# A change to a kernel

A Trainium2 kernel in raw Bass. Each change is traced through the code before it is run; then its result is given, and at the end why.

## The inputs

The reference program's inputs, by name, type and shape:

~~~text
x: float32 [32, 128, 128]
ctx_1024: float32 [32, 128, 128]
L0_attn_W_q: float32 [128, 128]
L0_attn_W_k: float32 [128, 128]
L0_attn_W_v: float32 [128, 128]
L0_attn_W_o: float32 [128, 128]
L0_attn_W_down_kv: float32 [128, 32]
L0_attn_W_up_k: float32 [32, 128]
L0_attn_W_up_v: float32 [32, 128]
L0_xattn_Wv: float32 [128, 128]
L0_xattn_bv: float32 [128]
L0_xattn_Wo: float32 [128, 128]
L0_xattn_bo: float32 [128]
L0_ffn_ln_g: float32 [128]
L0_ffn_ln_b: float32 [128]
L0_ffn_router_w: float32 [128, 8]
L0_ffn_eg: float32 [8, 128]
L0_ffn_eb: float32 [8, 128]
L0_ffn_W1: float32 [8, 128, 512]
L0_ffn_b1: float32 [8, 512]
L0_ffn_W2: float32 [8, 128, 512]
L0_ffn_b2: float32 [8, 512]
L0_ffn_Wo: float32 [8, 512, 128]
L0_ffn_bo: float32 [8, 128]
~~~

## The kernel

This version passes the check below. Parts that the changes do not touch are left out, as marked.

~~~python
from contextlib import ExitStack
import concourse.bass as bass
from concourse import mybir
F32 = mybir.dt.float32
I32 = mybir.dt.int32
U32 = mybir.dt.uint32
ALU = mybir.AluOpType
ACT = mybir.ActivationFunctionType
AX = mybir.AxisListType
P = 128
EPS = 1e-5
LAMBDA = 0.01
NEG = -3.0e38
def decoder_layer(nc, x, ctx_in, W_q, W_k, W_v, W_o, W_down, W_upk, W_upv, xWv, xbv, xWo, xbo,
                  ln_g, ln_b, router, eg, eb, W1, b1, W2, b2, Wo, bo, out):
    B, S, D = x.shape
    assert S == P and D == P
    H = 16
    HD = D // H
    DL = W_down.shape[1]
    HALF = H // 2
    E, _, HID = W1.shape
    CH = HID // P
    GH = 32 // HD
    GRP = H // GH
    SCALE = float(D) ** -0.5
    TILE = 2 * P
# ... lines 28 to 34 stand in the diff
    LATE = FULLS - FULL
    kind = [2] * (FULL + LATE - 2 * (E - 1)) + [2, 2, 1] * (E - 1)
    assert len(kind) == TILES and sum(kind) * P == 2 * N + (E - 1) * P
# ... lines 38 to 44 stand in the diff
    with ExitStack() as es:
        def sb(name, shape, dt=F32):
            return es.enter_context(nc.sbuf_tensor(name, shape, dt))
        def sem(name):
            return es.enter_context(nc.semaphore(name))
        xall = sb("xall", [P, B, D])
        call = sb("call", [P, B, D])
        xhat = sb("xhat", [P, B, RW])
# ... lines 53 to 55 left out
        ident = sb("ident", [P, P])
# ... lines 57 to 68 left out
        mhalf = sb("mhalf", [P, 4])
        eps_col = sb("eps_col", [P, 4])
# ... lines 71 to 102 left out
        top = sb("top", [P, B, E])
# ... lines 104 to 111 left out
        fill = sb("fill", [P, 2, RW])
        thr = sb("thr", [P, 2 * MAXT]); tile_no = sb("tile_no", [P, TILES])
        iota_i = sb("iota_i", [P, B + 2 + 2 * E + 2 * MAXT + TILES], I32)
        ps_s = es.enter_context(nc.psum_tensor("ps_s", [P, 2, 4, S], F32))
        ps_t = es.enter_context(nc.psum_tensor("ps_t", [P, 2, 512], F32))
        ps_a = es.enter_context(nc.psum_tensor("ps_a", [P, 512], F32))
        ps_m = es.enter_context(nc.psum_tensor("ps_m", [P, 3, 4, P], F32))
# ... lines 119 to 134 left out
        mixed = sem("mixed"); decayq = [sem(f"decayed{i}") for i in range(4)]
        sums_inv = sem("sums_inv"); attT_ready = sem("attT_ready"); projected = sem("projected")
        stat1 = sem("stat1"); mean1 = sem("mean1"); eps1 = sem("eps1"); rstd1 = sem("rstd1"); x1_ready = sem("x1_ready"); x1b_ready = sem("x1b_ready")
        c_trans = sem("c_trans"); cT_ready = sem("cT_ready"); vp_done = sem("vp_done"); vpT_ready = sem("vpT_ready")
        gram = sem("gram"); gm_ready = sem("gm_ready"); gmax_ready = sem("gmax_ready"); gexp = sem("gexp")
        ginv = sem("ginv"); gA_ready = sem("gA_ready")
        o_done = sem("o_done"); oT_ready = sem("oT_ready"); x_out = sem("x_out")
        stat2 = sem("stat2"); mean2 = sem("mean2"); eps2 = sem("eps2"); nm_ready = sem("nm_ready"); nm1_ready = sem("nm1_ready"); gained = sem("gained"); scaled = sem("scaled"); rstd2 = sem("rstd2"); x2_ready = sem("x2_ready")
        xc_ready = sem("xc_ready"); xf_ready = sem("xf_ready")
        stat4 = sem("stat4"); mean4 = sem("mean4"); eps4 = sem("eps4"); rstd4 = sem("rstd4"); xhat_ready = sem("xhat_ready")
        f_trans = sem("f_trans"); fT_ready = sem("fT_ready"); routed = sem("routed")
# ... lines 146 to 152 stand in the diff
        def ever(b):
            return 0 <= b < B
# ... lines 155 to 170 stand in the diff
        mine = sb("mine", [P, 2]); dest = sb("dest", [P, TILES, 2], U32)
        prt = sb("prt", [P, 3, PRM]); bot = sb("bot", [P, 3, D])
        xg = sb("xg", [P, 2, TILE])
        x2c = sb("x2c", [P, CH, TILE]); sil = sb("sil", [P, CH, TILE]); hid = sb("hid", [P, 2, CH, TILE])
        yt = sb("yt", [P, 2, 2, D])
        w_in = [sem("w_in0"), sem("w_in1")]; wo_in = [sem("wo_in0"), sem("wo_in1")]; s_in = [sem("s_in0"), sem("s_in1")]
        p_in = sem("p_in"); b_in = sem("b_in"); s_trans = sem("s_trans"); xg_ready = sem("xg_ready")
        up = sem("up"); biased = sem("biased"); clipped = sem("clipped"); silued = sem("silued")
        gated = sem("gated"); hid_ready = sem("hid_ready"); down = sem("down"); y_sum = sem("y_sum")
# ... lines 180 to 195 stand in the diff
        ps_x1 = [t[:, 2:4, :].rearrange("p a b -> p (a b)") for t in banks]
        def ps_y(n):
            return ps_m[:, 1 if n < MIXED else n % 2, 0:2, :].rearrange("p a b -> p (a b)")
# ... lines 199 to 205 left out
        def has(i, lag):
            return 0 <= i - lag < TILES
        with nc.Block() as block:
            @block.sync
            def _(sp):
# ... lines 211 to 220 left out
                sp.dma_start(offset_row[:, :], ln_b.rearrange("(a n) -> a n", a=1).to_broadcast([P, D])).then_inc(ld_p, 16)
                sp.dma_start(router_w[:, :], router).then_inc(ld_p, 16)
                def spread_keys(b):
# ... lines 224 to 229 left out
                    before(sp, scored, 2 * (b - 3) + 2)
# ... lines 231 to 245 stand in the diff
                    if i + 2 == 0:
                        sp.wait_ge(scattered, 32 * EARLY)
                    if i + 2 == FULL:
                        sp.wait_ge(rt_tab, 4)
                        sp.wait_ge(scattered, 32 * B)
# ... lines 251 to 255 left out
                    if has(i, 0):
                        down_one = expert(i)
                    if has(i, -2):
# ... lines 259 to 264 stand in the diff
                    if has(i, -1):
# ... lines 266 to 269 left out
                        sp.dma_start(w1t[:, q, :], W1[up_one].rearrange("a d h -> (a d) h")).then_inc(w_in[q], 16)
# ... lines 271 to 283 stand in the diff
                sp.wait_ge(stored, 16 * B // 2)
            @block.gpsimd
            def _(pool):
                pool.memset(ident[:, :], 0.0).then_inc(cst, 1)
                pool.wait_ge(cst, 1)
                pool.affine_select(out=ident[:, :], in_=ident[:, :], compare_op=ALU.not_equal, fill=1.0,
                                   base=0, pattern=[[-1, P]], channel_multiplier=1).then_inc(cst, 1)
                pool.iota(setup[:, 7, :].bitcast(I32), pattern=[[-1, P]], base=0, channel_multiplier=1).then_inc(cst, 1)
                pool.memset(blkneg[:, :, :], 0.0).then_inc(cst, 1)
                pool.wait_ge(cst, 4)
                pool.affine_select(out=blkneg[:, :, :], in_=blkneg[:, :, :], compare_op=ALU.is_ge, fill=NEG,
                                   base=0, pattern=[[-HD, H], [0, HD]], channel_multiplier=1).then_inc(cst, 1)
                pool.wait_ge(cst, 5)
                pool.affine_select(out=blkneg[:, :, :], in_=blkneg[:, :, :], compare_op=ALU.is_ge, fill=NEG,
                                   base=HD - 1, pattern=[[HD, H], [0, HD]], channel_multiplier=-1).then_inc(cst, 1)
                pool.memset(mhalf[:, :], -0.5).then_inc(cst, 1)
                pool.memset(eps_col[:, :], EPS).then_inc(cst, 1)
                pool.memset(shift2[:, 0:1], EPS).then_inc(cst, 1)
                pool.memset(shift2[:, 1:2], EPS * EPS / (1.0 + EPS)).then_inc(cst, 1)
# ... lines 303 to 311 stand in the diff
                c = B + 2 + 2 * E
                pool.iota(iota_i[:, c:c + 2 * MAXT], pattern=[[P, 2 * MAXT]], base=0, channel_multiplier=0).then_inc(rcst, 1)
                pool.iota(iota_i[:, c + 2 * MAXT:c + 2 * MAXT + TILES], pattern=[[1, TILES]], base=0,
                          channel_multiplier=0).then_inc(rcst, 1)
                pool.wait_ge(rcst, 8)
                pool.affine_select(out=earlier[:, :], in_=ones[:, :], compare_op=ALU.is_ge, fill=0.0,
                                   base=-1, pattern=[[1, P]], channel_multiplier=-1).then_inc(rcst, 1)
# ... lines 319 to 324 stand in the diff
                pool.memset(line[:, :, :, 0:1], 0.0)
                pool.memset(line[:, 0, :, E + 1:E + 2], 2.0 * E * N)
                pool.memset(line[:, 1, :, E + 1:E + 2], float((E - 1) * N)).then_inc(line_ends, 1)
                pool.tensor_copy(cum[:, :], iota_i[:, B + 2 + E:B + 2 + 2 * E]).then_inc(rcst, 1)
                pool.tensor_copy(thr[:, :], iota_i[:, c:c + 2 * MAXT]).then_inc(rcst, 1)
                pool.tensor_copy(tile_no[:, :], iota_i[:, c + 2 * MAXT:c + 2 * MAXT + TILES]).then_inc(rcst, 1)
                pool.wait_ge(rcst, 16)
# ... lines 332 to 380 left out
                def count(b):
                    pool.wait_ge(ranked, b + 1)
                    pool.wait_ge(both_ready, b + 1)
                    pool.tensor_tensor(cum[:, :], cum[:, :], both[:, :], ALU.add).then_inc(cum_ready, 1)
                def place(b):
                    pool.wait_ge(row_ready, b + 1)
                    pool.tensor_copy(pos[:, b, :], row_f[:, b % 2, :]).then_inc(pos_ready, 1)
                def scatter(b):
                    if b == 0:
                        pool.wait_ge(filled, 16 * E)
                    if b == EARLY:
                        pool.wait_ge(scattered, 32 * EARLY)
# ... lines 393 to 401 stand in the diff
                    if has(i, -1):
                        n = i + 1
                        if n == 0:
                            pool.wait_ge(rt_tab, 1)
                            pool.wait_ge(ld_e, 16 * (3 + 2 * CH))
                        if n == FULL:
                            pool.wait_ge(rt_tab, 3)
# ... lines 409 to 412 left out
                        before(pool, y_sum, n - 2)
# ... lines 414 to 427 stand in the diff
                    if (i, place_) == (0, 2): place(B - 6); scatter(B - 6)
                    if (i, place_) == (1, 1): rstd1_of(B - 1)
                    if (i, place_) == (1, 2): rstd4_of(B - 3); biased_sum(B - 1)
                    if (i, place_) == (2, 0): rstd2_of(B - 2); count(B - 5)
# ... lines 432 to 434 left out
                    if (i, place_) == (5, 0): rstd2_of(B - 1); count(B - 4)
                    if (i, place_) == (5, 1): router_rows(B - 1)
                    if (i, place_) == (5, 2): place(B - 4); scatter(B - 4); choices(B - 3); tag(B - 3)
# ... lines 438 to 448 stand in the diff
                    if ever(s - 6): tag(s - 6)
# ... lines 450 to 458 left out
                    if s == -1:
                        pool.wait_ge(k_spread[0], 16)
# ... lines 461 to 466 stand in the diff
                            pool.dma_start(params[:, :, 1:2], eb.rearrange("e (p a) -> p e a", a=1)).then_inc(ld_e, 16)
# ... lines 468 to 472 left out
                        pool.dma_start(bo_rows[:, :, :],
                                       bo.rearrange("(a e) d -> a e d", a=1).to_broadcast([P, E, D])).then_inc(ld_e, 16)
# ... lines 475 to 486 stand in the diff
                pe.wait_ge(cst, 2)
                pe.wait_ge(su_v, 1)
                pe.transpose(m0a, setup[:, 0, :], ident[:, :]).then_inc(su_p, 1)
                pe.wait_ge(su_a, 1)
                pe.matmul(ps_m[0:DL, 0, 0, :], setup[:, 4, 0:DL], setup[:, 1, :], start=True, stop=True).then_inc(su_p, 1)
# ... lines 492 to 597 left out
                def score(b, pair):
# ... lines 599 to 606 left out
                    for i in range(2):
                        rows = slice(32 * (2 * pair + i), 32 * (2 * pair + i) + 32)
# ... lines 609 to 674 left out
                def rows(n):
# ... lines 676 to 717 left out
                for s in range(first_step, B + 1):
# ... lines 719 to 742 left out
                    if ever(s - 1): mix_sums(s - 1)
# ... lines 744 to 758 stand in the diff
                    return act.activation(out, in_, ACT.Copy)
# ... lines 760 to 814 left out
                def copy_v(b):
# ... lines 816 to 818 left out
                    rows = vpad[:, b % 2, :].rearrange("p (r w) -> p r w", r=GRP)[:, :, 0:GH * 32]
# ... lines 820 to 826 left out
                def exp_heads(b):
                    slot = 2 * (b % 2)
                    act.wait_ge(maxed0, b + 1)
                    for h in range(HALF):
                        done = act.activation(sc[:, slot, h, :], sc[:, slot, h, :], ACT.Exp, bias=rowmax[:, slot, h:h + 1])
# ... lines 832 to 846 left out
                def norm4(b):
                    act.wait_ge(xf_ready, b + 1)
                    act.wait_ge(nm_ready, b + 1)
                    act.activation(xhat[:, b, 0:D], xf[:, b % 2, :], ACT.Identity, bias=nm4[:, 0:1],
                                   scale=rs4[:, 0:1]).then_inc(xhat_ready, 1)
                def copy_p(b, i):
                    act.wait_ge(p_trans[i], b + 1)
                    before(act, mixed, b)
                    copy(pT[:, i, :], ps_t[:, i % 2, :]).then_inc(pT_ready[i], 1)
                def gram_exp(b):
# ... lines 857 to 876 stand in the diff
                        before(act, silued, 2 * (i - 1) + c // 2 + 1)
                    w = P * kind[i]
                    act.activation(x2c[:, c, 0:w], ps_x2[c][:, 0:w], ACT.Identity,
                                   bias=prt[:, i % 3, 2 + CH + c:3 + CH + c]).then_inc(biased, 1)
                def silu(i, h):
                    act.wait_ge(clipped, 2 * i + h + 1)
                    before(act, gated, CH * (i - 1) + 2 * h + 2)
                    w = P * kind[i]
                    act.activation(sil[:, 2 * h:2 * h + 2, 0:w], x2c[:, 2 * h:2 * h + 2, 0:w], ACT.Silu).then_inc(silued, 1)
# ... lines 886 to 892 stand in the diff
                    if (i, place) == (1, 3): norm1(B - 1)
# ... lines 894 to 900 stand in the diff
                    if (i, place) == (6, 1): copy_f(B - 2)
# ... lines 902 to 910 stand in the diff
                    if has(i, 1):
                        silu(i - 1, 1)
# ... lines 913 to 929 stand in the diff
# ... lines 930 to 940 left out
# ... lines 941 to 952 stand in the diff
# ... lines 953 to 956 left out
                dve.tensor_copy(gm[:, :], setup[:, 7, :].bitcast(I32)).then_inc(su_v, 1)
# ... lines 958 to 960 left out
                dve.memset(pick[:, :].rearrange("p (r w) -> p r w", r=GRP)[:, :, 0:HD], 1.0).then_inc(picked, 1)
# ... lines 962 to 1029 left out
                def centred(b):
                    dve.wait_ge(mean2, b + 1)
                    if b == 0:
                        dve.wait_ge(ld_p, 16 * 5)
                        dve.tensor_scalar(gain_row[:, :], gain_row[:, :], (1.0 + EPS) ** -0.5, None, ALU.mult).then_inc(gained, 1)
                        dve.wait_ge(gained, 1)
                    before(dve, xf_ready, b - 1)
                    dve.scalar_tensor_tensor(out=xc[:, b % 2, :], in0=m2a, scalar=mv2[:, 0:1], in1=gain_row[:, :],
                                             op0=ALU.subtract, op1=ALU.mult).then_inc(xc_ready, 1)
                def norm2(b):
                    dve.wait_ge(rstd2, b + 1)
                    dve.tensor_scalar(xall[:, b, :], m2a, mv2[:, 0:1], rs2[:, 0:1],
                                      ALU.subtract, ALU.mult).then_inc(x2_ready, 1)
                def stats4(b):
                    dve.wait_ge(xf_ready, b + 1)
                    before(dve, mean4, b)
                    dve.bn_stats(st4[:, :], xf[:, b % 2, :]).then_inc(stat4, 1)
                def aggr4(b):
                    dve.wait_ge(stat4, b + 1)
                    before(dve, nm_ready, b)
                    dve.bn_aggr(mv4[:, :], st4[:, :]).then_inc(mean4, 1)
                def shift4(b):
                    dve.wait_ge(rstd4, b + 1)
                    before(dve, xhat_ready, b)
                    dve.scalar_tensor_tensor(out=nm4[:, :], in0=mv4[:, 0:1], scalar=-1.0, in1=rs4[:, :],
                                             op0=ALU.mult, op1=ALU.mult).then_inc(nm_ready, 1)
# ... lines 1056 to 1078 left out
                def row_of(b):
                    dve.wait_ge(rank_read, b + 1)
                    before(dve, pos_ready, b - 1)
                    dve.tensor_reduce(row_f[:, b % 2, :], rnk[:, b % 2, :, :], AX.X, ALU.add).then_inc(row_ready, 1)
                count = [0]
                def link(ins):
                    count[0] += 1
                    ins.then_inc(rt, 1)
                    dve.wait_ge(rt, count[0])
# ... lines 1088 to 1099 left out
                def early_experts():
# ... lines 1101 to 1104 left out
                    dve.tensor_copy(texp[:, 0:FULL], ecol[0:1, 0:FULL]).then_inc(rt_tab, 1)
                def early_steps():
                    link(dve.tensor_scalar(lowest[:, :], base[:, :], -float(TILE), None, ALU.mult))
                    link(dve.scalar_tensor_tensor(out=lowest[:, :], in0=iota_e[:, :], scalar=float(N), in1=lowest[:, :],
                                                  op0=ALU.mult, op1=ALU.add))
# ... lines 1110 to 1121 stand in the diff
                REST = TILES - FULL
                def late_counts():
                    dve.wait_ge(rt_cnt, 1)
                    dve.wait_ge(line_ends, 1)
# ... lines 1126 to 1155 left out
                def late_starts():
# ... lines 1157 to 1162 left out
                    link(dve.scalar_tensor_tensor(out=line[:, 0, 1, 1:E + 1], in0=lowest[:, :], scalar=float(P),
                                                  in1=row0[:, :], op0=ALU.mult, op1=ALU.add))
                def late_steps():
                    link(dve.tensor_tensor(rise[:, :, :, :], line[:, :, :, 1:E + 2], line[:, :, :, 0:E + 1], ALU.subtract))
# ... lines 1167 to 1190 stand in the diff
                    dve.tensor_scalar(two, two, 20.0, -20.0,
                                      ALU.min, ALU.max).then_inc(clipped, 1)
                def gate(i, h, par):
# ... lines 1194 to 1196 left out
                    for c in (2 * h, 2 * h + 1):
                        dve.scalar_tensor_tensor(out=hid[:, par, c, 0:w], in0=ps_x1[c][:, 0:w],
                                                 scalar=prt[:, i % 3, 2 + c:3 + c], in1=sil[:, c, 0:w], op0=ALU.add, op1=ALU.mult).then_inc(gated, 1)
# ... lines 1200 to 1202 left out
                def sum_y(i, par):
# ... lines 1204 to 1207 left out
                    dve.tensor_tensor(yt[:, par, 0:a, :], ps_y(i)[:, 0:a * D].rearrange("p (a d) -> p a d", a=a),
                                      bot[:, i % 3, :].unsqueeze(1).to_broadcast([P, a, D]), ALU.add).then_inc(y_sum, 1)
                    dve.wait_ge(y_sum, i + 1)
                    dve.tensor_scalar(yt[:, par, 0:a, :], yt[:, par, 0:a, :], 1e4, -1e4,
                                      ALU.min, ALU.max).then_inc(y_ready, 1)
                def take_rows(n):
# ... lines 1214 to 1216 left out
                    before(dve, up, CH * (n - 1))
# ... lines 1218 to 1242 stand in the diff
                    if (i, place) == (6, 3): own_rank(B - 3)
                    if (i, place) == (7, 1): row_of(B - 3); best(B - 2); best_index(B - 2); one_hot(B - 2); shift4(B - 1)
                    if (i, place) == (7, 4): own_rank(B - 2)
                    if (i, place) == (8, 1): row_of(B - 2)
# ... lines 1247 to 1253 stand in the diff
                    if (i, place) == (11, 3): late_starts()
# ... lines 1255 to 1275 left out
                for s in range(first_step, B):
# ... lines 1277 to 1280 left out
                    if ever(s - 4): aggr4(s - 4)
                    if ever(s - 2): gram_inv(s - 2)
# ... lines 1283 to 1288 stand in the diff
                    if ever(s + 2): decayed_scores(s + 2, 0)
# ... lines 1290 to 1303 left out
                    if s - 7 == EARLY: early_rows()
                    if ever(s + 2): decayed_scores(s + 2, 3)
                    if ever(s - 1) and s < B - 1: masked_gram(s - 1)
# ... lines 1307 to 1328 stand in the diff
        'L0_ffn_W2', 'L0_ffn_b2', 'L0_ffn_Wo', 'L0_ffn_bo']
_OUTS = [((32, 128, 128), 'float32')]
def kernel(**inputs):
# ... lines 1332 to 1346 left out
    got = tuple(r.results[0][f"out_{i}_dram"] for i in range(len(_OUTS)))
    return got[0]
~~~

## The check

Each version is built for the chip and then run in the instruction-level simulator with its race detector on. The run must end, and the outputs must be finite and agree with the reference within bounds. A version can fail by a data race, a semaphore race, a deadlock, NaN or inf, wrong values, a read of memory that it has not written, or a refusal by the build. The simulator fills memory that was never written with NaN and refuses most reads of bytes that still belong to an earlier tile. The race detector takes semaphore waits and drains, with what follows from them, as order. Queue order serves between TensorE's matmuls and transposes, except in the row-tile case below; on another engine it does not order a compute instruction's write after an earlier compute instruction's read, whatever the distance. It also counts as data races, when nothing orders them, two engines on one PSUM bank and 32-partition quadrant, reads included; two matmuls from different row tiles of one tiling mode into one bank and quadrant; and two Pool instructions in which different Q7 cores both read or both write the same 16 partitions, the cores being counted from each operand's start partition. A wait on an engine's compute instruction covers its earlier compute instructions. Most reads of SBUF or PSUM bytes last written under another tensor's name are refused, padding included.

## Change 1, to the kernel above

~~~diff
--- before.py
+++ after.py
@@ -28,7 +28,7 @@
     N = B * S
     TILES = 2 * N // TILE + E - 1
     MAXT = N // TILE
-    RW = D + 2
+    RW = D + 4
     EARLY = B - 9
     FULL = (2 * P * EARLY - E * (TILE - 1)) // TILE
     FULLS = 2 * N // TILE
@@ -38,7 +38,7 @@
     entry = [(0 if kind[n] == 2 else FULLS) + kind[:n].count(kind[n]) for n in range(TILES)]
     PRM = 2 + 2 * CH
     xs_dram = nc.dram_tensor("expert_in", [E * N, RW], F32)
-    ys_dram = nc.dram_tensor("expert_out", [2 * N + TILE, D], F32)
+    ys_dram = nc.dram_tensor("token_sum", [N + TILE, D], F32)
     KIMG_H = HD * GH * S + S
     KIMG = H * KIMG_H
     kimg = nc.dram_tensor("key_image", [2, KIMG], F32)
@@ -146,7 +146,7 @@
         top_ready = sem("top_ready"); logits_read = sem("logits_read"); oh_ready = sem("oh_ready")
         both_ready = sem("both_ready"); ranked = sem("ranked"); cum_ready = sem("cum_ready")
         rank_read = sem("rank_read"); row_ready = sem("row_ready"); pos_ready = sem("pos_ready"); tagged = sem("tagged")
-        line_ends = sem("line_ends"); eps5 = sem("eps5"); picked = sem("picked")
+        line_ends = sem("line_ends"); row_nos = sem("row_nos"); eps5 = sem("eps5"); picked = sem("picked")
         def before(eng, s, v):
             if v > 0:
                 eng.wait_ge(s, v)
@@ -155,16 +155,17 @@
         def upto(eng, s, b):
             before(eng, s, min(b, B - 1) + 1)
         first_step = -2
-        gate1 = sb("gate1", [P, B]); gate2 = sb("gate2", [P, B])
+        gsum2 = sb("gsum2", [P, 2]); weight = sb("weight", [P, TILES, 2])
+        no_row = sb("no_row", [P, 2, 2]); spare = sb("spare", [P, 2, 2]); no_row_i = sb("no_row_i", [P, 2, 2], I32); shared = sb("shared", [P, TILES])
         cnt = sb("cnt", [P, E]); need = sb("need", [P, E, 2 * MAXT])
         ntiles = sb("ntiles", [P, E]); used = sb("used", [P, E]); tile_end = sb("tile_end", [P, E]); base = sb("base", [P, E])
         lowest = sb("lowest", [P, E])
         halved = sb("halved", [P, 2, E]); over = sb("over", [P, E]); row0 = sb("row0", [P, E])
         fbase = sb("fbase", [P, E + 1]); hbase = sb("hbase", [P, E + 1])
         line = sb("line", [P, 2, 2, E + 2]); rise = sb("rise", [P, 2, 2, E + 1])
-        begun = sb("begun", [P, TILES, E + 1]); work = sb("work", [1, 2, TILES, E + 1])
+        begun = sb("begun", [P, TILES, E + 1]); work = sb("work", [P, 2, TILES, E + 1])
         ecol = sb("ecol", [P, TILES]); texp = sb("texp", [1, TILES], I32)
-        srow_f = sb("srow_f", [1, 2, TILES]); srow = sb("srow", [1, TILES], I32)
+        srow_f = sb("srow_f", [P, 2, TILES]); srow = sb("srow", [1, TILES], I32)
         rt = sem("rt"); rt_gap = sem("rt_gap"); rt_exp = sem("rt_exp"); rt_cnt = sem("rt_cnt"); rt_tab = sem("rt_tab")
         w1t = sb("w1t", [P, 2, HID]); w2t = sb("w2t", [P, 2, HID]); wot = sb("wot", [P, 2, CH, D])
         xst = sb("xst", [P, 2, 2, RW])
@@ -180,16 +181,12 @@
         y_ready = sem("y_ready"); y_out = sem("y_out")
         own = sem("own"); aimed = sem("aimed")
         LOADS = [(0, 2), (2, 2)] + [(t, 4) for t in range(4, B, 4)]
-        g12 = sb("g12", [P, 2, B, D])
         st5 = sb("st5", [P, B, 6]); mv5 = sb("mv5", [P, B, 2]); rs5 = sb("rs5", [P, B]); nm5 = sb("nm5", [P, B])
         got = [sem(f"got{i}") for i in range(len(LOADS))]; stored = sem("stored")
-        gates_ready = sem("gates_ready"); spread = sem("spread"); summed = sem("summed")
+        weighed = sem("weighed"); weighed0 = sem("weighed0"); weighed1 = sem("weighed1"); y_gated = sem("y_gated")
+        kept = sem("kept"); dumped = sem("dumped"); gate_exp = sem("gate_exp"); gate_ready = sem("gate_ready")
         stat5 = sem("stat5"); mean5 = sem("mean5"); rstd5 = sem("rstd5")
         nm5_ready = sem("nm5_ready"); fin_ready = sem("fin_ready")
-        diag = [call[:, :, :], xhat[:, :, 0:D]]
-        def sum_bank(t):
-            return (ps_s[:, 0, 0, :], ps_s[:, 1, 0, :], ps_t[:, 0, 0:D], ps_t[:, 1, 0:D], ps_a[:, 0:D],
-                    ps_m[:, 0, 0, :], ps_m[:, 1, 0, :], ps_m[:, 2, 0, :])[t % 8]
         MIXED = 8
         banks = [ps_s[:, 0], ps_s[:, 1]] + [ps_t[:, k, :].rearrange("p (a b) -> p a b", a=4) for k in (1, 0)]
         ps_x2 = [t[:, 0:2, :].rearrange("p a b -> p (a b)") for t in banks]
@@ -231,15 +228,24 @@
                     sp.dma_start(kbd[:, b % 3, :, :].rearrange("p j s -> p (j s)"),
                                  bass.AP(img.tensor, img.offset, [[GH * KIMG_H, P // 32], [GH * S, 32], [1, GH * S]])
                                  ).then_inc(k_spread[b % 2], 16)
+                def keep(b):
+                    if b == EARLY:
+                        sp.wait_ge(kept, 16 * EARLY)
+                    sp.wait_ge(x2_ready, b + 1)
+                    sp.dma_start(ys_dram[0:N, :].rearrange("(p b) d -> p b d", p=P)[:, b, :], xall[:, b, :]).then_inc(kept, 16)
                 sp.wait_ge(k_clear, 32)
                 for b in range(B):
                     spread_keys(b)
+                    if ever(b - 5):
+                        keep(b - 5)
                     if b == 1:
                         sp.dma_start(call[:, 0:4, :], ctx_in[0:4].rearrange("b s d -> s b d")).then_inc(ld_c, 16)
                     if b % 4 == 2 and b + 2 < B:
                         n = b + 2
                         sp.dma_start(xall[:, n:n + 4, :], x[n:n + 4].rearrange("b s d -> s b d")).then_inc(ld_x, 16)
                         sp.dma_start(call[:, n:n + 4, :], ctx_in[n:n + 4].rearrange("b s d -> s b d")).then_inc(ld_c, 16)
+                for b in range(B - 5, B - 2):
+                    keep(b)
                 def expert(n):
                     return bass.ds(sp.value_load(texp[0:1, entry[n]:entry[n] + 1], min_val=0, max_val=E - 1), 1)
                 def step(i, par):
@@ -259,6 +265,7 @@
                         n = i + 2
                         before(sp, s_trans, n - 1)
                         before(sp, aimed, n - 1)
+                        before(sp, weighed, n - 1)
                         sp.dma_start(xst[:, par, 0:kind[n], :],
                                      xs_dram[bass.ds(first, P * kind[n]), :].rearrange("(p a) d -> p a d", a=kind[n])
                                      ).then_inc(s_in[par], 16)
@@ -271,13 +278,16 @@
                     if has(i, 0):
                         before(sp, down, CH * (i - 1))
                         sp.dma_start(wot[:, par, :, :], Wo[down_one].rearrange("a (c p) d -> (a p) c d", c=CH)).then_inc(wo_in[par], 16)
+                    if i == 5:
+                        keep(B - 2)
+                    if i == 8:
+                        keep(B - 1)
                 sp.wait_ge(rt_tab, 2)
                 tiles(step, -2, TILES - 1)
                 sp.wait_ge(y_out, outs(TILES))
                 for i, (t, n) in enumerate(LOADS):
-                    sp.dma_start(g12[:, :, t:t + n, :],
-                                 ys_dram[0:2 * N, :].rearrange("(k p b) d -> p k b d", k=2, p=P)[:, :, t:t + n, :]
-                                 ).then_inc(got[i], 16)
+                    sp.dma_start(xall[:, t:t + n, :],
+                                 ys_dram[0:N, :].rearrange("(p b) d -> p b d", p=P)[:, t:t + n, :]).then_inc(got[i], 16)
                 for t in range(0, B, 2):
                     sp.wait_ge(fin_ready, t + 2)
                     sp.dma_start(out[t:t + 2].rearrange("b s d -> s b d"), xall[:, t:t + 2, :]).then_inc(stored, 16)
@@ -303,9 +313,9 @@
                 pool.wait_ge(cst, 10)
                 pool.memset(ones[:, :], 1.0).then_inc(rcst, 1)
                 pool.memset(fill[:, :, :], 0.0).then_inc(rcst, 1)
-                pool.iota(iota_i[:, 0:B], pattern=[[1, B]], base=N, channel_multiplier=B).then_inc(rcst, 1)
+                pool.iota(iota_i[:, 0:B], pattern=[[1, B]], base=0, channel_multiplier=B).then_inc(rcst, 1)
                 c = B
-                pool.iota(iota_i[:, c:c + 2], pattern=[[1, 2]], base=2 * N, channel_multiplier=2).then_inc(rcst, 1)
+                pool.iota(iota_i[:, c:c + 2], pattern=[[1, 2]], base=N, channel_multiplier=2).then_inc(rcst, 1)
                 pool.iota(iota_i[:, c + 2:c + 2 + E], pattern=[[1, E]], base=0, channel_multiplier=0).then_inc(rcst, 1)
                 pool.iota(iota_i[:, c + 2 + E:c + 2 + 2 * E], pattern=[[N // P, E]], base=0,
                           channel_multiplier=0).then_inc(rcst, 1)
@@ -319,6 +329,12 @@
                 pool.tensor_copy(xhat[:, :, D], iota_i[:, 0:B]).then_inc(rcst, 1)
                 pool.tensor_copy(fill[:, :, D], iota_i[:, B:B + 2]).then_inc(rcst, 1)
                 pool.memset(fill[:, :, D + 1], -1.0).then_inc(rcst, 1)
+                pool.iota(no_row_i[:, 0, :], pattern=[[1, 2]], base=N, channel_multiplier=1).then_inc(row_nos, 1)
+                pool.iota(no_row_i[:, 1, :], pattern=[[1, 2]], base=N, channel_multiplier=2).then_inc(row_nos, 1)
+                pool.wait_ge(row_nos, 2)
+                pool.tensor_copy(spare[:, :, :], no_row_i[:, :, :]).then_inc(row_nos, 1)
+                pool.wait_ge(row_nos, 3)
+                pool.tensor_scalar(no_row[:, :, :], spare[:, :, :], -float(N), None, ALU.add).then_inc(row_nos, 1)
                 pool.tensor_copy(iota_e[:, :], iota_i[:, B + 2:B + 2 + E]).then_inc(rcst, 1)
                 pool.memset(fbase[:, 0:1], 0.0)
                 pool.memset(hbase[:, 0:1], 0.0)
@@ -393,9 +409,19 @@
                     pool.wait_ge(pos_ready, b + 1)
                     pool.wait_ge(xhat_ready, b + 1)
                     pool.wait_ge(tagged, b + 1)
+                    pool.wait_ge(gate_ready, b + 1)
                     for k in range(2):
                         pool.indirect_dma_start(xs_dram[:, :], bass.IndirectOffsetOnAxis(ap=pos[:, b, k:k + 1], axis=0),
                                                 xhat[:, b, :], None).then_inc(scattered, 16)
+                def weigh(n):
+                    a, rows = kind[n], xst[:, n % 2, 0:kind[n], :]
+                    pool.wait_ge(s_in[n % 2], 8 * (n - n % 2) + 16)
+                    pool.tensor_tensor(weight[:, n, 0:a], rows[:, :, D + 1], ecol[:, entry[n]:entry[n] + 1].to_broadcast([P, a]),
+                                       ALU.is_equal).then_inc(weighed0, 1)
+                    pool.wait_ge(weighed0, n + 1)
+                    pool.tensor_tensor(weight[:, n, 0:a], weight[:, n, 0:a], rows[:, :, D + 2], ALU.max).then_inc(weighed1, 1)
+                    pool.wait_ge(weighed1, n + 1)
+                    pool.tensor_tensor(weight[:, n, 0:a], weight[:, n, 0:a], rows[:, :, D + 3], ALU.mult).then_inc(weighed, 1)
                 def expert_step(i):
                     par = i % 2
                     beside(i, 0)
@@ -414,14 +440,21 @@
                         pool.tensor_copy(bot[:, n % 3, :],
                                          bo_rows[:, bass.ds(e, 1), :].rearrange("p a n -> p (a n)")).then_inc(b_in, 1)
                     beside(i, 1)
+                    if has(i, -1):
+                        weigh(i + 1)
                     if has(i, 2):
                         n = i - 2
-                        pool.wait_ge(y_ready, n + 1)
+                        pool.wait_ge(y_gated, n + 1)
                         pool.wait_ge(aimed, n + 1)
+                        if n == 0:
+                            pool.wait_ge(dumped, 16)
+                            pool.wait_ge(kept, 16 * EARLY)
+                        if n == FULL:
+                            pool.wait_ge(kept, 16 * B)
                         before(pool, y_out, outs(n))
                         for a in range(kind[n]):
                             pool.indirect_dma_start(ys_dram[:, :], bass.IndirectOffsetOnAxis(ap=dest[:, n, a:a + 1], axis=0),
-                                                    yt[:, par, a, :], None).then_inc(y_out, 16)
+                                                    yt[:, par, a, :], None, compute_op=ALU.add).then_inc(y_out, 16)
                     beside(i, 2)
                 def beside(i, place_):
                     if (i, place_) == (0, 1): rstd4_of(B - 4); choices(B - 5); tag(B - 5)
@@ -438,11 +471,12 @@
                     if (i, place_) == (6, 1): rstd4_of(B - 1)
                     if (i, place_) == (6, 2): count(B - 3)
                     if (i, place_) == (7, 1): choices(B - 2); tag(B - 2); place(B - 3)
-                    if (i, place_) == (7, 2): scatter(B - 3); count(B - 2)
+                    if (i, place_) == (7, 2): count(B - 2)
                     if (i, place_) == (8, 1): choices(B - 1); tag(B - 1); place(B - 2)
-                    if (i, place_) == (8, 2): scatter(B - 2)
                     if (i, place_) == (9, 0): count(B - 1)
-                    if (i, place_) == (9, 2): place(B - 1); scatter(B - 1)
+                    if (i, place_) == (9, 1): scatter(B - 3)
+                    if (i, place_) == (9, 2): place(B - 1); scatter(B - 2)
+                    if (i, place_) == (10, 2): scatter(B - 1)
                 for s in range(first_step, B + 1):
                     if s == B: expert_step(-1)
                     if ever(s - 7): place(s - 7)
@@ -461,6 +495,7 @@
                         for e in range(E):
                             pool.dma_start(xs_dram[e * N:e * N + TILE, :].rearrange("(p a) d -> p a d", a=2),
                                            fill[:, :, :]).then_inc(filled, 16)
+                        pool.dma_start(ys_dram[N:N + TILE, :].rearrange("(p a) d -> p a d", a=2), fill[:, :, 0:D]).then_inc(dumped, 16)
                     if s == 0:
                         with nc.allow_non_contiguous_dma(reason="parameters of one element per partition, once"):
                             pool.dma_start(params[:, :, 0:1], eg.rearrange("e (p a) -> p e a", a=1)).then_inc(ld_e, 16)
@@ -475,12 +510,12 @@
                 for i in range(TILES + 2):
                     expert_step(i)
                 pool.wait_ge(y_out, outs(TILES))
-                for u in range(B // 2):
-                    two = slice(2 * u, 2 * u + 2)
-                    pool.wait_ge(mean5, 2 * u + 2)
-                    pool.tensor_tensor(rs5[:, two], mv5[:, two, 1], eps_col[:, 0:2], ALU.add).then_inc(eps5, 1)
+                for u in range(B // 4):
+                    four = slice(4 * u, 4 * u + 4)
+                    pool.wait_ge(mean5, 4 * u + 4)
+                    pool.tensor_tensor(rs5[:, four], mv5[:, four, 1], eps_col[:, 0:4], ALU.add).then_inc(eps5, 1)
                     pool.wait_ge(eps5, u + 1)
-                    pool.tensor_tensor(rs5[:, two], rs5[:, two], mhalf[:, 0:2], ALU.pow).then_inc(rstd5, 1)
+                    pool.tensor_tensor(rs5[:, four], rs5[:, four], mhalf[:, 0:4], ALU.pow).then_inc(rstd5, 1)
             @block.tensor
             def _(pe):
                 pe.wait_ge(ld_k, 16 * 5)
@@ -744,15 +779,6 @@
                     if ever(s): trans_p(s, 0)
                 for i in range(TILES + 1):
                     expert_step(i)
-                pe.wait_ge(y_sum, TILES)
-                pe.wait_ge(spread, 1)
-                for i, (t0, n) in enumerate(LOADS):
-                    pe.wait_ge(got[i], 16)
-                    for t in range(t0, t0 + n):
-                        before(pe, fin_ready, t - 7)
-                        pe.matmul(sum_bank(t), ident[:, :], xall[:, t, :], start=True, stop=False)
-                        pe.matmul(sum_bank(t), diag[0][:, t, :], g12[:, 0, t, :], start=False, stop=False)
-                        pe.matmul(sum_bank(t), diag[1][:, t, :], g12[:, 1, t, :], start=False, stop=True).then_inc(summed, 1)
             @block.scalar
             def _(act):
                 def copy(out, in_):
@@ -857,20 +883,17 @@
                     act.wait_ge(gmax_ready, b + 1)
                     before(act, gA_ready, b)
                     act.activation(gex[:, :], gm[:, :], ACT.Exp, bias=gmax[:, 0:1], accum_out=gsum[:, 0:1]).then_inc(gexp, 1)
-                def diagonals(k):
-                    if k == 0:
-                        act.wait_ge(gates_ready, 1)
-                        act.wait_ge(scattered, 32 * B)
-                        act.wait_ge(gram, B)
-                        act.wait_ge(c_trans, B)
-                    for m in range(3 * k, min(3 * k + 3, 2 * B)):
-                        done = act.activation(diag[m % 2][:, m // 2, :], ident[:, :], ACT.Copy,
-                                              scale=(gate1, gate2)[m % 2][:, m // 2:m // 2 + 1])
-                        if m == 2 * B - 1:
-                            done.then_inc(spread, 1)
-                def gate_exp():
-                    act.wait_ge(rt_gap, 1)
-                    act.activation(gate2[:, :], gate1[:, :], ACT.Exp).then_inc(rt_exp, 1)
+                def gates(b):
+                    act.wait_ge(top_ready, b + 1)
+                    before(act, gate_ready, b - 1)
+                    act.activation(xhat[:, b, D + 2:D + 4], top[:, b, 0:2], ACT.Exp, scale=-1.0, bias=top[:, b, 1:2],
+                                   accum_out=gsum2[:, b % 2:b % 2 + 1]).then_inc(gate_exp, 1)
+                def gate_rows(i):
+                    act.wait_ge(y_ready, i + 1)
+                    act.wait_ge(weighed, i + 1)
+                    for a in range(kind[i]):
+                        done = act.activation(yt[:, i % 2, a, :], yt[:, i % 2, a, :], ACT.Copy, scale=weight[:, i, a:a + 1])
+                    done.then_inc(y_gated, 1)
                 def bias(i, c, par):
                     act.wait_ge(up, CH * i + c + 1)
                     if c % 2 == 0:
@@ -886,7 +909,7 @@
                 def beside(i, place):
                     if (i, place) == (0, 1): norm4(B - 5); copy_f(B - 5); copy_c(B - 2)
                     if (i, place) == (0, 2): copy_vp(B - 2)
-                    if (i, place) == (0, 3): gram_exp(B - 2)
+                    if (i, place) == (0, 3): gram_exp(B - 2); gates(B - 5)
                     if (i, place) == (0, 4): second_weights(B - 2)
                     if (i, place) == (1, 1): norm4(B - 4)
                     if (i, place) == (1, 2): copy_o(B - 2)
@@ -894,7 +917,7 @@
                     if (i, place) == (2, 1): copy_f(B - 4); copy_c(B - 1)
                     if (i, place) == (2, 2): copy_vp(B - 1)
                     if (i, place) == (3, 1): norm4(B - 3)
-                    if (i, place) == (3, 2): gram_exp(B - 1)
+                    if (i, place) == (3, 2): gram_exp(B - 1); gates(B - 4)
                     if (i, place) == (3, 4): second_weights(B - 1)
                     if (i, place) == (4, 1): copy_o(B - 1)
                     if (i, place) == (5, 1): copy_f(B - 3)
@@ -902,9 +925,10 @@
                     if (i, place) == (6, 2): norm4(B - 2)
                     if (i, place) == (7, 1): copy_f(B - 1)
                     if (i, place) == (8, 1): norm4(B - 1)
+                    if (i, place) == (8, 4): gates(B - 3); gates(B - 2)
+                    if (i, place) == (9, 1): gates(B - 1)
                 def expert_step(i):
                     par = i % 2
-                    if i == 11: gate_exp()
                     if has(i, 0):
                         act.wait_ge(p_in, i + 1)
                         bias(i, 0, par)
@@ -913,17 +937,18 @@
                     beside(i, 1)
                     if has(i, 0):
                         bias(i, 1, par)
-                        if i >= FULL:
-                            diagonals(i - FULL)
                         beside(i, 2)
                         bias(i, 2, par)
                         silu(i, 0)
                         beside(i, 3)
                         bias(i, 3, par)
                         beside(i, 4)
+                    if has(i, 2):
+                        gate_rows(i - 2)
                 for s in range(first_step, B + 2):
                     if ever(s - 4): copy_vp(s - 4)
                     if ever(s - 7): norm4(s - 7)
+                    if ever(s - 7): gates(s - 7)
                     if ever(s - 4): gram_exp(s - 4)
                     if ever(s + 1): copy_k(s + 1)
                     if ever(s + 1): copy_q(s + 1)
@@ -941,12 +966,11 @@
                     if ever(s - 1): copy_p(s - 1, 0)
                     if ever(s - 1): copy_p(s - 1, 1)
                     if s == -1: other_weights()
-                for i in range(TILES + 1):
+                for i in range(TILES + 2):
                     expert_step(i)
                 for t in range(B):
-                    act.wait_ge(nm5_ready, t // 2 + 1)
-                    act.wait_ge(summed, t + 1)
-                    act.activation(xall[:, t, :], sum_bank(t), ACT.Identity, bias=nm5[:, t:t + 1],
+                    act.wait_ge(nm5_ready, t // 4 + 1)
+                    act.activation(xall[:, t, :], xall[:, t, :], ACT.Identity, bias=nm5[:, t:t + 1],
                                    scale=rs5[:, t:t + 1]).then_inc(fin_ready, 1)
             @block.vector
             def _(dve):
@@ -1110,12 +1134,12 @@
                     link(dve.tensor_tensor(cnt[:, 1:E], lowest[:, 1:E], lowest[:, 0:E - 1], ALU.subtract))
                     link(dve.tensor_copy(cnt[:, 0:1], lowest[:, 0:1]))
                 def early_rows():
-                    link(dve.tensor_tensor(work[:, 0, 0:FULL, 0:E], begun[0:1, 0:FULL, 0:E],
+                    link(dve.tensor_tensor(work[0:1, 0, 0:FULL, 0:E], begun[0:1, 0:FULL, 0:E],
                                            cnt[0:1, :].unsqueeze(1).to_broadcast([1, FULL, E]), ALU.mult))
-                    link(dve.tensor_reduce(srow_f[:, 0, 0:FULL], work[:, 0, 0:FULL, 0:E], AX.X, ALU.add))
-                    link(dve.scalar_tensor_tensor(out=srow_f[:, 0, 0:FULL], in0=tile_no[0:1, 0:FULL], scalar=float(TILE),
-                                                  in1=srow_f[:, 0, 0:FULL], op0=ALU.mult, op1=ALU.add))
-                    dve.tensor_copy(srow[:, 0:FULL], srow_f[:, 0, 0:FULL]).then_inc(rt_tab, 1)
+                    link(dve.tensor_reduce(srow_f[0:1, 0, 0:FULL], work[0:1, 0, 0:FULL, 0:E], AX.X, ALU.add))
+                    link(dve.scalar_tensor_tensor(out=srow_f[0:1, 0, 0:FULL], in0=tile_no[0:1, 0:FULL], scalar=float(TILE),
+                                                  in1=srow_f[0:1, 0, 0:FULL], op0=ALU.mult, op1=ALU.add))
+                    dve.tensor_copy(srow[:, 0:FULL], srow_f[0:1, 0, 0:FULL]).then_inc(rt_tab, 1)
                     link(dve.tensor_scalar(used[:, :], base[:, :], -1.0, float(FULL), ALU.mult, ALU.add))
                     link(dve.scalar_tensor_tensor(out=used[:, :], in0=used[:, :], scalar=0.0, in1=ntiles[:, :],
                                                   op0=ALU.max, op1=ALU.min))
@@ -1167,24 +1191,20 @@
                     for k, some in ((0, slice(0, LATE)), (1, slice(LATE, REST))):
                         n = some.stop - some.start
                         link(dve.tensor_tensor(work[:, :, some, :],
-                                               begun[0:1, some, :].unsqueeze(1).to_broadcast([1, 2, n, E + 1]),
-                                               rise[0:1, :, k, :].unsqueeze(2).to_broadcast([1, 2, n, E + 1]), ALU.mult))
+                                               begun[:, some, :].unsqueeze(1).to_broadcast([P, 2, n, E + 1]),
+                                               rise[:, :, k, :].unsqueeze(2).to_broadcast([P, 2, n, E + 1]), ALU.mult))
                 def late_rows():
                     link(dve.tensor_reduce(srow_f[:, :, 0:REST], work[:, :, 0:REST, :], AX.X, ALU.add))
-                    link(dve.scalar_tensor_tensor(out=srow_f[:, 0, 0:LATE], in0=tile_no[0:1, 0:LATE], scalar=float(TILE),
+                    link(dve.scalar_tensor_tensor(out=srow_f[:, 0, 0:LATE], in0=tile_no[:, 0:LATE], scalar=float(TILE),
                                                   in1=srow_f[:, 0, 0:LATE], op0=ALU.mult, op1=ALU.add))
-                    link(dve.scalar_tensor_tensor(out=srow_f[:, 0, LATE:REST], in0=tile_no[0:1, 0:E - 1], scalar=float(P),
+                    link(dve.scalar_tensor_tensor(out=srow_f[:, 0, LATE:REST], in0=tile_no[:, 0:E - 1], scalar=float(P),
                                                   in1=srow_f[:, 0, LATE:REST], op0=ALU.mult, op1=ALU.add))
-                    dve.tensor_tensor(srow[:, FULL:TILES], srow_f[:, 0, 0:REST], srow_f[:, 1, 0:REST],
+                    link(dve.tensor_tensor(shared[:, FULL:TILES], srow_f[:, 0, 0:REST], srow_f[:, 1, 0:REST], ALU.subtract))
+                    dve.tensor_tensor(srow[:, FULL:TILES], srow_f[0:1, 0, 0:REST], srow_f[0:1, 1, 0:REST],
                                       ALU.min).then_inc(rt_tab, 1)
-                def gates_gap():
-                    dve.wait_ge(top_ready, B)
-                    dve.tensor_tensor(gate1[:, :], top[:, :, 1], top[:, :, 0], ALU.subtract).then_inc(rt_gap, 1)
-                def gates():
-                    dve.wait_ge(rt_exp, 1)
-                    link(dve.tensor_scalar(gate1[:, :], gate2[:, :], 1.0, None, ALU.add))
-                    link(dve.reciprocal(gate1[:, :], gate1[:, :]))
-                    dve.tensor_tensor(gate2[:, :], gate2[:, :], gate1[:, :], ALU.mult).then_inc(gates_ready, 1)
+                def gate_inv(b):
+                    dve.wait_ge(gate_exp, b + 1)
+                    dve.reciprocal(xhat[:, b, D + 3:D + 4], gsum2[:, b % 2:b % 2 + 1]).then_inc(gate_ready, 1)
                 def clip(i, h):
                     dve.wait_ge(biased, CH * i + 2 * h + 2)
                     two = x2c[:, 2 * h:2 * h + 2, 0:P * kind[i]]
@@ -1218,25 +1238,30 @@
                     a = kind[n]
                     dve.tensor_scalar(xg[:, par, 0:a * P], ps_x(n)[:, 0:a * P], prt[:, n % 3, 0:1], prt[:, n % 3, 1:2],
                                       ALU.mult, ALU.add).then_inc(xg_ready, 1)
+                    if n < FULL:
+                        dve.tensor_copy(dest[:, n, :], xst[:, par, :, D]).then_inc(aimed, 1)
+                        return
+                    if n == FULL:
+                        dve.wait_ge(row_nos, 4)
                     before(dve, aimed, n)
-                    dve.tensor_scalar(mine[:, 0:a], xst[:, par, 0:a, D + 1], ecol[:, entry[n]:entry[n] + 1], -float(N),
-                                      ALU.is_equal, ALU.mult).then_inc(own, 1)
-                    dve.wait_ge(own, n + 1)
-                    dve.tensor_tensor(dest[:, n, 0:a], mine[:, 0:a], xst[:, par, 0:a, D], ALU.add).then_inc(aimed, 1)
+                    dve.scalar_tensor_tensor(out=mine[:, 0:a], in0=no_row[:, a - 1, 0:a], scalar=shared[:, entry[n]:entry[n] + 1],
+                                             in1=spare[:, a - 1, 0:a], op0=ALU.is_lt, op1=ALU.mult).then_inc(own, 1)
+                    dve.wait_ge(own, n - FULL + 1)
+                    dve.tensor_tensor(dest[:, n, 0:a], mine[:, 0:a], xst[:, par, 0:a, D], ALU.max).then_inc(aimed, 1)
                 def beside(i, place):
-                    if (i, place) == (0, 1): row_of(B - 6); stats4(B - 4); aggr4(B - 4)
+                    if (i, place) == (0, 1): row_of(B - 6); gate_inv(B - 6); stats4(B - 4); aggr4(B - 4)
                     if (i, place) == (0, 3): masked_gram(B - 2); best(B - 5); gram_max(B - 2); best_index(B - 5); one_hot(B - 5)
                     if (i, place) == (0, 4): shift4(B - 4); gram_inv(B - 2)
                     if (i, place) == (1, 1): stats1(B - 1); aggr1(B - 1); stats4(B - 3); aggr4(B - 3)
                     if (i, place) == (1, 3): shift1(B - 1)
                     if (i, place) == (2, 1): stats2(B - 2); aggr2(B - 2); own_rank(B - 5)
                     if (i, place) == (2, 3): centred(B - 2); norm2(B - 2)
-                    if (i, place) == (2, 4): row_of(B - 5); shift4(B - 3)
+                    if (i, place) == (2, 4): row_of(B - 5); gate_inv(B - 5); shift4(B - 3)
                     if (i, place) == (3, 2): masked_gram(B - 1); best(B - 4); gram_max(B - 1); best_index(B - 4); one_hot(B - 4)
                     if (i, place) == (3, 4): gram_inv(B - 1)
                     if (i, place) == (4, 1): stats4(B - 2); aggr4(B - 2)
                     if (i, place) == (4, 4): stats2(B - 1); aggr2(B - 1); own_rank(B - 4)
-                    if (i, place) == (5, 1): centred(B - 1); norm2(B - 1); row_of(B - 4)
+                    if (i, place) == (5, 1): centred(B - 1); norm2(B - 1); row_of(B - 4); gate_inv(B - 4)
                     if (i, place) == (5, 3): shift4(B - 2)
                     if (i, place) == (5, 4): best(B - 3); best_index(B - 3); one_hot(B - 3)
                     if (i, place) == (6, 1): stats4(B - 1); aggr4(B - 1)
@@ -1247,7 +1272,8 @@
                     if (i, place) == (8, 2): best(B - 1); best_index(B - 1); one_hot(B - 1)
                     if (i, place) == (9, 1): own_rank(B - 1)
                     if (i, place) == (9, 2): row_of(B - 1)
-                    if (i, place) == (9, 5): gates_gap()
+                    if (i, place) == (9, 3): gate_inv(B - 3); gate_inv(B - 2)
+                    if (i, place) == (9, 5): gate_inv(B - 1)
                     if (i, place) == (10, 1): late_counts()
                     if (i, place) == (10, 5): late_tiles()
                     if (i, place) == (11, 1): late_experts()
@@ -1283,6 +1309,7 @@
                     if ever(s + 1): decayed_scores(s + 1, 2)
                     if ever(s - 1): stats1(s - 1)
                     if ever(s - 6): row_of(s - 6)
+                    if ever(s - 6): gate_inv(s - 6)
                     if ever(s - 1): aggr1(s - 1)
                     if ever(s + 1): row_max(s + 1, 1)
                     if ever(s - 4): shift4(s - 4)
@@ -1307,22 +1334,21 @@
                     if ever(s - 4) and s < B - 1: best(s - 4)
                 for i in range(TILES + 2):
                     expert_step(i)
-                    if i == 12: gates()
                 def last_stats(t):
-                    dve.wait_ge(summed, t + 1)
-                    dve.bn_stats(st5[:, t, :], sum_bank(t)).then_inc(stat5, 1)
+                    dve.wait_ge(got[0 if t < 2 else 1 if t < 4 else t // 4 + 1], 16)
+                    dve.bn_stats(st5[:, t, :], xall[:, t, :]).then_inc(stat5, 1)
                 def last_aggr(t):
                     dve.wait_ge(stat5, t + 1)
                     dve.bn_aggr(mv5[:, t, :], st5[:, t, :]).then_inc(mean5, 1)
                 def last_shift(u):
-                    two = slice(2 * u, 2 * u + 2)
+                    four = slice(4 * u, 4 * u + 4)
                     dve.wait_ge(rstd5, u + 1)
-                    dve.scalar_tensor_tensor(out=nm5[:, two], in0=mv5[:, two, 0], scalar=-1.0, in1=rs5[:, two],
+                    dve.scalar_tensor_tensor(out=nm5[:, four], in0=mv5[:, four, 0], scalar=-1.0, in1=rs5[:, four],
                                              op0=ALU.mult, op1=ALU.mult).then_inc(nm5_ready, 1)
-                for t in range(B + 4):
+                for t in range(B + 8):
                     if ever(t): last_stats(t)
                     if ever(t - 1): last_aggr(t - 1)
-                    if t % 2 == 1 and ever(t - 4): last_shift((t - 4) // 2)
+                    if t % 4 == 3 and ever(t - 7): last_shift((t - 7) // 4)
 _INS = ['x', 'ctx_1024', 'L0_attn_W_q', 'L0_attn_W_k', 'L0_attn_W_v', 'L0_attn_W_o', 'L0_attn_W_down_kv',
         'L0_attn_W_up_k', 'L0_attn_W_up_v', 'L0_xattn_Wv', 'L0_xattn_bv', 'L0_xattn_Wo', 'L0_xattn_bo',
         'L0_ffn_ln_g', 'L0_ffn_ln_b', 'L0_ffn_router_w', 'L0_ffn_eg', 'L0_ffn_eb', 'L0_ffn_W1', 'L0_ffn_b1',
~~~

### Trace

1. Hunks in order.
   - `RW` becomes D+4. `ys_dram` becomes `token_sum`, N+TILE rows.
   - Semaphore `row_nos` is added. `gate1`, `gate2`, `g12`, `diag` and `sum_bank` go. `gsum2`, `weight`, `no_row`, `spare` and `shared` come. `work` and `srow_f` grow to P partitions.
   - SP: `keep(b)` stores x2 rows, there is a wait on `weighed`, and the final loads go into `xall`.
   - Pool: iota bases, row numbers, `weigh`, accumulating scatter, moved `scatter` calls, a `dumped` fill, `rs5` in fours.
   - PE: the final matmuls are removed.
   - ACT: `gates`, `gate_rows`, final activation from `xall`.
   - DVE: late tables on P partitions, `gate_inv`, new `dest`, final statistics from `xall`.

2. Gate arithmetic. `gates` writes exp(top1 - top[k]), so D+2 holds e = exp(top1 - top0) ≤ 1 and D+3 holds 1. `gsum2` is 1+e, and `gate_inv` overwrites D+3 with 1/(1+e). `weigh` forms max(first-choice flag, e) times D+3, which is 1/(1+e) for the first choice and e/(1+e) for the second. For a fill row the flag is -1==e → 0, e is 0 and D+3 is 0, because all of `fill` is memset; the weight is 0. The values are right.

3. Does the scatter of xhat see D+2 and D+3? `pool.wait_ge(gate_ready, b + 1)` follows `gate_inv(b)`, which waits `gate_exp` ≥ b+1. Both columns are ordered. `gsum2` slot b%2 is reused after `before(act, gate_ready, b - 1)`, that is after `gate_inv(b-2)`.

4. Row numbers. Token index is p*B+b with base 0, and `keep` writes `(p b) d`, the same map. Fill indices are N+2p+a, inside N+TILE. `no_row` is p for one-row tiles and 2p+a for two-row tiles, matching `"(p a) d -> p a d"`. The `row_nos` count runs 2, 3, 4, and DVE waits for 4 at n == FULL. `rcst` counts are untouched.

5. Accumulation counts a row twice unless overlaps are dropped; the old overwrite did not care. `shared` is planned start minus limit, while `srow` takes the minimum. A row with `no_row < shared` goes to `spare`, and max with the index keeps it at or above N. A negative `shared` drops nothing. For an unused tile the end value 2*E*N makes `shared` huge, so every row is dumped. Entries match: kind 2 uses FULL onward, kind 1 uses FULLS = FULL+LATE onward. `link` orders `shared` before its readers on DVE.

6. The Trainium skill's DMA page warns that an accumulate must not run beside another access of the same bytes. Within a tile, tokens of one expert are distinct, and spare rows are 2p+a. Between tiles there is `before(pool, y_out, outs(n))`. Initial values: tile 0 waits `dumped` 16 and `kept` 16*EARLY, and SP holds `keep(EARLY)` until that count, so no later store can fill it. Tiles before FULL hold only batches below EARLY (`FULL` counts whole tiles that their 2*P*EARLY rows are sure to fill); later stores hit other rows. Tile FULL waits `kept` 16*B. Spare and fill indices of the same tile row are equal, so dumped and fill rows do not collide within a call.

7. `xst` reuse. SP loads n after `weighed` ≥ n-1, so `weigh(n-2)` has ended. `weigh` waits s_in: n=0 and 1 → 16, n=2 → 32. `ecol` is covered by `rt_tab` 1 at n=0 and 3 at n=FULL in the same Pool step. The lines that write late `ecol` are left out. No cycle shows: `weigh(i+1)` in Pool step i needs a load from SP step i-1, which needs `weigh(i-1)` from Pool step i-2.

8. `yt`: `gate_rows` waits `y_ready` and `weighed`, and its last copy carries `y_gated`. Pool scatters after that. ACT runs to TILES+2, so the last two tiles are covered.

9. SP waits in the main loop: `keep(b-5)` needs `norm2(b-5)`. By the printed tail (`stats2(B-2)` is the first one beside the experts), that falls near DVE step b-3, which touches scores up to b-1, already spread. In the expert loop, i=5 waits for DVE (2,3) and i=8 for DVE (5,1). Both are earlier steps.

10. Main-loop gates: ACT does `gates(b)` at s=b+7, DVE does `gate_inv(b)` at s=b+6. Is that a backward wait? `shift4(b)` at DVE b+4 already waits for `norm4(b-1)` at ACT b+6, so ACT's step number leads by two. `gates(b)` needs `best(b)` and `gate_inv(b-2)`, both of DVE step b+4. This closes.

11. Tail gates. `gates(B-5)` at (0,3) meets `best(B-5)` at DVE (0,3); `gates(B-4)` at (3,2) meets DVE (3,2). At ACT (8,4), `gates(B-3)` and `gates(B-2)` need `best` from (5,4) and (7,1), and `gate_inv(B-4)` from (5,1). At ACT (9,1), `gates(B-1)` needs `gate_ready` ≥ B-2, which is `gate_inv(B-3)` at DVE (9,3). ACT (9,1) stands before `bias(9, 1, par)`. Would DVE reach place 3 of step 9 without `clip(9,0)`, which needs `biased` ≥ 38? The DVE body of `expert_step` is left out. Printed waits put place 4 after `clip(0,0)` (`gram_inv` needs ACT (0,3), which follows `silu(0,0)`), but place 3 is fixed on neither side. If `clip(i,0)` precedes place 3, this is a deadlock; otherwise it closes. It stays open.

12. Pool (9,1) `scatter(B-3)` waits for the same `gate_inv`. The `prt` and `bot` copies for tile 10 come earlier in that Pool step, so no printed line makes DVE (9,3) need what Pool does later. `scatter(B-1)` at (10,2) follows `gate_inv(B-1)` at (9,5), and SP needs all scatters only at i=13.

13. Late tables on P partitions: `line`, `rise`, `begun`, `lowest` and `tile_no` are all P-partition tensors. The writers of `begun` are left out; `ecol`, a P-partition tensor also read per partition, is in line with full rows.

14. End. `got` index: t=0→0, 2→1, 4→2, 28→8, matching LOADS. SP loads after all `y_out`, which follows all `kept`, so `xall` may be overwritten. `last_shift(u)` runs at t=4u+7, up to 35 < B+8 with B=32. ACT's in-place write of batch t waits for the shift of its four, after their statistics. PE's removed block takes `summed` and `spread` with it, and no printed line still waits on either.

15. Legality and space: the accumulating scatter is issued from Pool, where the Trainium skill's DMA page puts accumulation. The Pool operands are in SBUF. `g12` frees 32 KiB per partition, more than the additions.

16. Weighing: values, races and space close on printed lines. The one open risk is the wait of step 11, a hang if the unseen DVE order puts the first clip before place 3. The riskiest new access, the accumulate into `token_sum`, is closed by `before(pool, y_out, outs(n))` with the `kept` waits. The forecast is a narrow pass, with deadlock as the alternative.

Verdict before the run: it passes the check (chance of passing: 59 in 100).

### Result

The version was refused by the build.

~~~text
AssertionError: tensor_tensor on nc.gpsimd: is_equal with in0 dt.float32, in1 dt.float32 and out dt.float32 has no Pool-engine datapath: with a floating-point out the Pool engine runs only pow, or add, subtract and mult on floating-point inputs (neuron-cc: NCC_IBIR766 "the Pool engine only supports pow/add/subtract/mult for float TensorTensor", or NCC_IXCG966 / NCC_IXCG083 when in0 is a 32- or 64-bit integer); use nc.vector.tensor_tensor
  line 295, in decoder_layer: @block.gpsimd
  line 481, in _: if s == B: expert_step(-1)
  line 444, in expert_step: weigh(i + 1)
  line 419, in weigh: pool.tensor_tensor(weight[:, n, 0:a], rows[:, :, D + 1], ecol[:, entry[n]:entry[n] + 1].to_broadcast([P, a]),
~~~

## Trying a fix

The message refuses `tensor_tensor` on `nc.gpsimd` with `is_equal` and float32 inputs and output: with a floating-point output, Pool runs only pow, add, subtract and mult there. Change 1 added `weigh(n)`, whose first instruction compares column `D + 1` with `ecol` on Pool. Its second uses `ALU.max`, which the same list excludes; only its last, `ALU.mult`, is allowed. The repair can form max(flag, e) on another engine and still signal `weighed` once per tile. DVE fits: `take_rows(n)` already reads `xst` for `dest`, the earlier version compared the same two operands there, and SP already holds the reload by `aimed`. Keeping the product there too avoids a Pool wait on DVE. The other printed Pool `tensor_tensor` instructions use add or pow.

~~~diff
--- before.py
+++ after.py
@@ -184,5 +184,5 @@
         st5 = sb("st5", [P, B, 6]); mv5 = sb("mv5", [P, B, 2]); rs5 = sb("rs5", [P, B]); nm5 = sb("nm5", [P, B])
         got = [sem(f"got{i}") for i in range(len(LOADS))]; stored = sem("stored")
-        weighed = sem("weighed"); weighed0 = sem("weighed0"); weighed1 = sem("weighed1"); y_gated = sem("y_gated")
+        weighed = sem("weighed"); weighed0 = sem("weighed0"); y_gated = sem("y_gated")
         kept = sem("kept"); dumped = sem("dumped"); gate_exp = sem("gate_exp"); gate_ready = sem("gate_ready")
         stat5 = sem("stat5"); mean5 = sem("mean5"); rstd5 = sem("rstd5")
@@ -414,13 +414,4 @@
                         pool.indirect_dma_start(xs_dram[:, :], bass.IndirectOffsetOnAxis(ap=pos[:, b, k:k + 1], axis=0),
                                                 xhat[:, b, :], None).then_inc(scattered, 16)
-                def weigh(n):
-                    a, rows = kind[n], xst[:, n % 2, 0:kind[n], :]
-                    pool.wait_ge(s_in[n % 2], 8 * (n - n % 2) + 16)
-                    pool.tensor_tensor(weight[:, n, 0:a], rows[:, :, D + 1], ecol[:, entry[n]:entry[n] + 1].to_broadcast([P, a]),
-                                       ALU.is_equal).then_inc(weighed0, 1)
-                    pool.wait_ge(weighed0, n + 1)
-                    pool.tensor_tensor(weight[:, n, 0:a], weight[:, n, 0:a], rows[:, :, D + 2], ALU.max).then_inc(weighed1, 1)
-                    pool.wait_ge(weighed1, n + 1)
-                    pool.tensor_tensor(weight[:, n, 0:a], weight[:, n, 0:a], rows[:, :, D + 3], ALU.mult).then_inc(weighed, 1)
                 def expert_step(i):
                     par = i % 2
@@ -441,6 +432,4 @@
                                          bo_rows[:, bass.ds(e, 1), :].rearrange("p a n -> p (a n)")).then_inc(b_in, 1)
                     beside(i, 1)
-                    if has(i, -1):
-                        weigh(i + 1)
                     if has(i, 2):
                         n = i - 2
@@ -1239,4 +1228,8 @@
                     dve.tensor_scalar(xg[:, par, 0:a * P], ps_x(n)[:, 0:a * P], prt[:, n % 3, 0:1], prt[:, n % 3, 1:2],
                                       ALU.mult, ALU.add).then_inc(xg_ready, 1)
+                    dve.scalar_tensor_tensor(out=weight[:, n, 0:a], in0=xst[:, par, 0:a, D + 1], scalar=ecol[:, entry[n]:entry[n] + 1],
+                                             in1=xst[:, par, 0:a, D + 2], op0=ALU.is_equal, op1=ALU.max).then_inc(weighed0, 1)
+                    dve.wait_ge(weighed0, n + 1)
+                    dve.tensor_tensor(weight[:, n, 0:a], weight[:, n, 0:a], xst[:, par, 0:a, D + 3], ALU.mult).then_inc(weighed, 1)
                     if n < FULL:
                         dve.tensor_copy(dest[:, n, :], xst[:, par, :, D]).then_inc(aimed, 1)
~~~

No comparison or maximum is left in a printed Pool `tensor_tensor`, and the DVE pair gives the same weights. Its only new wait is on its own `weighed0`, counted once per tile, so it adds no cycle; `weighed` still reaches n + 1 for SP and ACT. What the refusal hid remains: the accumulating scatter has yet to be built, and the wait of `gates(B - 1)` for `gate_inv(B - 3)` may still deadlock. A pass is somewhat more likely than not. Chance of passing: 66 in 100.

The patched version deadlocked.

~~~text
DeadlockException: Deadlock detected!
simulate(): machine quiescent with 5 timeline(s) still parked — deadlock:
  Core 0: PE waits for SP, SP waits for DVE, DVE waits for PE.
  Core 0: PE is stuck at I-9405 (EventSemaphore, just before kernel.py:709): s_in0 (Sem210) is 0 and must be >= 16. SP I-343 (DMACopy, kernel.py:269) would add 16, but comes 6 instructions after I-327, where SP is stuck; 19 more instructions would add to it.
  Core 0: SP is stuck at I-327 (DMACopy, kernel.py:235): x2_ready (Sem176) is 29 and must be >= 30. DVE I-16510 (TensorScalarPtr, kernel.py:1054) would add 1, but comes 19 instructions after I-16481, where DVE is stuck; 2 more instructions would add to it.
[cut]
~~~

### A second try, on top of the first

The first fault is gone: the version builds, and a deadlock that the refusal hid now shows. SP is held on `x2_ready` 30, which is b = 29, or B - 3, in `keep`: the last turn of `range(B - 5, B - 2)`. Its first load of `xst` comes later, so `s_in0` is 0; PE waits there for 16, and DVE, waiting for PE, never reaches the instruction that would raise `x2_ready` to 30. Change 1 put that store before `tiles(step, -2, TILES - 1)`. It must follow the load; joining `keep(B - 2)` at i = 5 keeps batch order and adds no later requirement. Step 11's open wait is mended too: `gates(B - 1)` at (9, 1) needs `gate_inv(B - 3)` at (9, 3), likely behind the first clip. At (9, 4) both biases of that clip are done.

~~~diff
--- before.py
+++ after.py
@@ -245,5 +245,5 @@
                         sp.dma_start(xall[:, n:n + 4, :], x[n:n + 4].rearrange("b s d -> s b d")).then_inc(ld_x, 16)
                         sp.dma_start(call[:, n:n + 4, :], ctx_in[n:n + 4].rearrange("b s d -> s b d")).then_inc(ld_c, 16)
-                for b in range(B - 5, B - 2):
+                for b in range(B - 5, B - 3):
                     keep(b)
                 def expert(n):
@@ -280,4 +280,5 @@
                         sp.dma_start(wot[:, par, :, :], Wo[down_one].rearrange("a (c p) d -> (a p) c d", c=CH)).then_inc(wo_in[par], 16)
                     if i == 5:
+                        keep(B - 3)
                         keep(B - 2)
                     if i == 8:
@@ -916,5 +917,5 @@
                     if (i, place) == (8, 1): norm4(B - 1)
                     if (i, place) == (8, 4): gates(B - 3); gates(B - 2)
-                    if (i, place) == (9, 1): gates(B - 1)
+                    if (i, place) == (9, 4): gates(B - 1)
                 def expert_step(i):
                     par = i % 2
~~~

`keep(B - 4)` needs `x2_ready` 29, which the message shows reached, so SP gets to the load of tile 0. `kept` still totals 16 * B before tile FULL. `gate_inv(B - 1)` at (9, 5) now waits for ACT (9, 4), which should need nothing that DVE does later. The left-out placement of PE and DVE work, a race in the accumulating stores, and wrong values remain possible, since the run stopped before them. Chance of passing: 66 in 100.

The patched version passed the check.

The passing run confirms that the patched version builds and ends with values in bounds (not run on a chip). The patch cures both faults: the compare and maximum left Pool, and batch B - 3 is stored after tile 0's load. It gives up weighing on Pool and the earlier store. Moving `gates(B - 1)` rests on a guess at left-out lines, and no run tested it alone, so that hunk is not proven.

## Why change 1 failed

The rule of the first fault comes from the build's message. Before the change the compare stood in `dve.tensor_scalar`, and every printed Pool `tensor_tensor` used add or pow.

The second fault follows from each queue's program order: an engine held at a wait issues nothing behind it. Before the change, no store of x2 stood between SP's key spreading and its first tile loads.

On a chip. The build refuses this version, so no program exists and nothing reaches a chip.

The trace in hindsight. Step 15 went wrong: "The Pool operands are in SBUF." It checked memory and took any ALU operation to be legal on Pool, though step 2 had already named the flag and the max. Moving a compare to another engine called for a check of the operation with its dtypes.

Step 9 went wrong as well. It estimated that `norm2(b-5)` falls near DVE step b-3, and so passed the `keep` calls inside the main loop, then took up those at i=5 and i=8. It skipped the three calls between them, `keep(B - 5)` to `keep(B - 3)`, which stand before SP's first load of `xst`. Asking what SP still owed the other engines behind that wait would have shown the risk, though the order of PE and DVE there is left out.

Step 16 carries both on: "The one open risk is the wait of step 11" is false, because the compare on Pool and `keep(B - 3)` were two more. Its alternative, deadlock, did come in the second run, but at the wait for `x2_ready`. Whether the wait of step 11 would hang stays open: the first patched version stopped before it, and the passing one had `gates(B - 1)` at (9, 4).

Step 6 has a slip that decided nothing: "spare rows are 2p+a" holds, counted from N, for two-row tiles only. The first `iota` into `no_row_i` makes them p for one-row tiles, as step 4 had read for `no_row`.

To carry over. When a change moves elementwise work to Pool, check each operation together with its input and output dtypes: a float32 `tensor_tensor` there takes add, subtract, mult or pow, not a compare or a maximum. When it adds a wait to a queue, list what that queue still has to issue behind it, and check that the awaited work needs none of it.
